# A change to a kernel

A Trainium2 kernel in Tile for eight cores. Each change is traced through the code before it is run; then its result is given, and at the end why.

## The inputs

From the reference program:

~~~python
kernel_name = 'mk_vit_tower_d1_tok_img4096_r4_a9e5e8'
~~~

The reference program's inputs, by name, type and shape, before any split over the cores:

~~~text
x: bfloat16 [32, 64, 64, 2]
L0_tok_A_abslog: bfloat16 [64, 64]
L0_tok_A_phase: bfloat16 [64, 64]
L0_attn_Wq: bfloat16 [1024, 4096]
L0_attn_Wk: bfloat16 [1024, 1024]
L0_attn_Wv: bfloat16 [1024, 1024]
L0_attn_Wo: bfloat16 [4096, 1024]
L0_ffn_gate_w: bfloat16 [8, 1024]
L0_ffn_base_w: bfloat16 [1024, 1024]
L0_ffn_base_b: bfloat16 [1024]
L0_ffn_lora_A: bfloat16 [8, 16, 1024]
L0_ffn_lora_B: bfloat16 [8, 1024, 16]
~~~

## The kernel

This version passes the check below.

~~~python
import math
import ml_dtypes
import numpy as np
from concourse import mybir
from concourse.kernels.custom_comms.mesh import (
    tile_mesh_allgather_device,
    tile_mesh_alltoall_device,
)
BF = mybir.dt.bfloat16
F32 = mybir.dt.float32
ALU = mybir.AluOpType
ACT = mybir.ActivationFunctionType
AX = mybir.AxisListType
GROUP = [list(range(8))]
CORES = ("core_a", "core_b", "hbm")
TWO_PI = 2.0 * math.pi
ROUND = 1.5 * 2.0**23
GCLAMP = 80.0
def input_shard_spec():
    return {
        "x": (None, CORES, None, None),
        "L0_tok_A_abslog": (CORES, None),
        "L0_tok_A_phase": (CORES, None),
    }
def _tables():
    p = np.arange(128)
    t = p % 64
    c = {}
    c["ident"] = np.eye(128)
    same = (p[:, None] // 64) == (p[None, :] // 64)
    tri = (t[:, None] <= t[None, :]).astype(np.float64) - (t[:, None] <= 31)
    c["tri"] = np.where(same, tri, 0.0)
    half = np.arange(64)
    inv = 1.0 / 10000.0 ** (2.0 * half / 128)
    fr = t[:, None] * inv[None, :]
    cos, sin = np.cos(fr), np.sin(fr)
    c["cosk"] = np.concatenate([cos, cos], 1)
    c["sink"] = np.concatenate([-sin, sin], 1)
    s = 1.0 / math.sqrt(128.0)
    c["cosq"] = c["cosk"] * s
    c["sinq"] = c["sink"] * s
    col = np.arange(64)
    valid = col[None, :] <= t[:, None]
    c["madd"] = np.tile(np.where(valid, 0.0, -1e30), (1, 4))
    c["m01"] = np.where(valid, 1.0, 0.0)
    c["ones"] = np.full((128, 128), 1.0 / 1024)
    names = ["ident", "tri", "cosk", "sink", "cosq", "sinq", "madd", "m01", "ones"]
    pos, at = {}, 0
    for n in names:
        pos[n] = (at, at + c[n].shape[1])
        at += c[n].shape[1]
    bf = np.concatenate([c[n] for n in names], 1).astype(ml_dtypes.bfloat16)
    mult = np.concatenate([np.arange(128), 128 * np.arange(8), 128 * np.arange(8)])
    off = np.zeros((128, 144))
    lo, hi = slice(0, 64), slice(64, 128)
    off[lo, 0:128], off[hi, 0:128] = 0.25, 0.0
    off[lo, 128:136], off[hi, 128:136] = 0.25, 0.5
    off[lo, 136:144], off[hi, 136:144] = 0.5, 0.75
    f = off.astype(np.float32)
    bd = np.zeros((8, 8, 144))
    for h in range(8):
        bd[h, h] = mult
    return bf, pos, f, bd.reshape(8, 1152).astype(ml_dtypes.bfloat16)
def kernel(tc, ins, outs):
    nc = tc.nc
    out = outs[0]
    bf_np, pos, f_np, bd_np = _tables()
    cb_d = nc.inline_tensor(bf_np, name="cb_table")
    bd_d = nc.inline_tensor(bd_np, name="bd_table")
    cf_d = nc.inline_tensor(f_np, name="cf_table")
    x_d, al_d, ph_d = ins["x"], ins["L0_tok_A_abslog"], ins["L0_tok_A_phase"]
    wq_d, wk_d, wv_d, wo_d = (ins["L0_attn_W" + n] for n in "qkvo")
    gw_d, bw_d, bb_d = ins["L0_ffn_gate_w"], ins["L0_ffn_base_w"], ins["L0_ffn_base_b"]
    la_d, lb_d = ins["L0_ffn_lora_A"], ins["L0_ffn_lora_B"]
    V, S, G, T = nc.vector, nc.scalar, nc.gpsimd, nc.tensor
    def after(inst, *earlier):
        for e in earlier:
            tc.add_manual_dep(
                inst.ins,
                e.ins.name,
                mybir.DependencyInfo(mybir.DependencyClass.NoSync, mybir.DependencyReason.DATA),
                reason="engine order",
            )
        return inst
    with tc.sbuf_pool(name="main", bufs=1) as mp, tc.psum_pool(name="ps", bufs=1) as pp:
        def bank(tag, bufs=1, dt=F32):
            return pp.tile([128, 512 if dt == F32 else 1024], dt, tag=tag, bufs=bufs, name=tag)
        mm_ps = lambda name="mm": bank("mm", 2)
        tr_ps = lambda name="tr": bank("tr", 1, BF)
        sa_ps = lambda name="sa": bank("sa")
        pt_ps = lambda name="pt": bank("pt")
        ot_ps = lambda name="ot": bank("ot")
        ac_ps = lambda name="ac": bank("ac", 2)
        NLE = "natural_log_exp_and_others"
        S.preload_act_table_set(NLE)
        ring = tc.sbuf_pool(name="ring", bufs=5)
        wp = ring.__enter__()
        tokp = tc.sbuf_pool(name="tokp", bufs=1)
        kp = tokp.__enter__()
        NID = 128
        cb = mp.tile([128, bf_np.shape[1]], BF, name="cb")
        al = kp.tile([8, 2, 2, 64], BF, name="al")
        bd = kp.tile([8, 1152], BF, name="bd")
        xs = kp.tile([128, 2, 128], BF, name="xs")
        cf = kp.tile([128, 144], F32, name="cf")
        for w, src in enumerate((al_d, ph_d)):
            nc.sync.dma_start(
                out=al[:, w], in_=src[:, :].unsqueeze(1).broadcast_to([8, 2, 64])
            )
        nc.scalar.dma_start(out=bd[:], in_=bd_d[:, :])
        idt = mp.tile([128, 128], BF, name="idt")
        nc.scalar.dma_start(out=idt[:], in_=cb_d[:, 0:NID])
        nc.sync.dma_start(
            out=xs[:], in_=x_d[:, :, :, :].rearrange("(a c) h n r -> (c h) a (n r)", a=2)
        )
        nc.sync.dma_start(out=cf[:], in_=cf_d[:, :])
        cst = {n: cb[:, a:b] for n, (a, b) in pos.items()}
        ident = idt[:]
        if True:
            def wchunk(src, gate=None, pool=None, tag="w"):
                w = (pool or wp).tile([128, 4096], BF, tag=tag, name=tag)
                v = w[:].rearrange("p (a n) -> p a n", a=src.shape[1])
                if gate is not None:
                    G.tensor_copy(w[0:1, 0:1], gate)
                nc.sync.dma_start(out=v, in_=src)
                return v
            rows = lambda d, n: d[n * 512 : (n + 1) * 512, :].rearrange("(k p) n -> p k n", p=128)
            cols = lambda d, n: d[:, n * 512 : (n + 1) * 512].rearrange("(k p) n -> p k n", p=128)
            bw = [wchunk(rows(bw_d, n)) for n in range(2)]
            nc.sync.dma_start(out=cb[:], in_=cb_d[:, :])
            la = kp.tile([128, 1024], BF, name="la")
            nc.sync.dma_start(out=la[:], in_=la_d[:, :, :].rearrange("e r d -> (e r) d"))
            gw = kp.tile([8, 1024], BF, name="gw")
            nc.sync.dma_start(out=gw[:], in_=gw_d[:, :])
            lb = kp.tile([128, 8, 8, 16], BF, name="lb")
            nc.sync.dma_start(out=lb[:], in_=lb_d[:, :, :].rearrange("e (p k) r -> p e k r", k=8))
            wk = [wchunk(cols(wk_d, 0))]
            lbk = kp.tile([128, 8, 8, 16], BF, name="lbk")
            G.tensor_copy(lbk[:].rearrange("p k e r -> p e k r"), lb[:])
            aps = ot_ps("aps")
            for w in range(2):
                T.matmul(
                    aps[:, 8 * w : 8 * w + 8],
                    lhsT=al[:, w].rearrange("h d n -> h (d n)"),
                    rhs=ident[0:8, 0:8],
                    start=True,
                    stop=True,
                )
            HB = ((0, 3), (3, 6), (6, 8))
            def outer(w, h0, h1, ps):
                T.matmul(
                    ps[:, 0 : (h1 - h0) * 144],
                    lhsT=al[:, w].rearrange("h d n -> h (d n)"),
                    rhs=bd[:, h0 * 144 : h1 * 144],
                    start=True,
                    stop=True,
                )
                return ps[:, 0 : (h1 - h0) * 144].rearrange("p (h k) -> p h k", k=144)
            mag_ps = [outer(0, *HB[i], p) for i, p in enumerate((ac_ps(), ac_ps(), sa_ps()))]
            ang_ps = [outer(1, *HB[i], p) for i, p in enumerate((mm_ps(), mm_ps(), pp.tile([128, 512], F32, tag="tr", name="trf")))]
            ang = kp.tile([128, 8, 144], F32, name="ang")
            rnd = kp.tile([128, 8, 144], F32, name="rnd")
            mag = kp.tile([128, 8, 144], F32, name="mag")
            tab = kp.tile([128, 8, 144], BF, name="tab")
            sm = kp.tile([128, 12, 2, 8], F32, name="sm")
            apt = kp.tile([128, 2, 8], F32, name="apt")
            s3 = lambda k: sm[:, k]
            V.tensor_copy(apt[:], aps[:, 0:16].rearrange("p (w h) -> p w h", w=2))
            V.tensor_scalar(s3(0)[:, 0], apt[:, 1], 1.0 / TWO_PI, 0.25, op0=ALU.mult, op1=ALU.add)
            V.tensor_scalar(s3(0)[:, 1], apt[:, 1], 1.0 / TWO_PI, None, op0=ALU.mult)
            V.tensor_scalar(s3(1), s3(0), ROUND, ROUND, op0=ALU.add, op1=ALU.subtract)
            V.tensor_tensor(s3(0), s3(0), s3(1), op=ALU.subtract)
            eA = kp.tile([128, 8], F32, name="eA")
            exps = [S.activation(eA[:], apt[:, 0], ACT.Exp)]
            for i, (h0, h1) in enumerate(HB):
                exps.append(S.activation(mag[:, h0:h1], mag_ps[i], ACT.Exp))
            sins = [after(S.activation(s3(2), s3(0), ACT.Sin, scale=TWO_PI), *exps)]
            for i, (h0, h1) in enumerate(HB):
                V.scalar_tensor_tensor(
                    ang[:, h0:h1],
                    ang_ps[i],
                    1.0 / TWO_PI,
                    cf[:].unsqueeze(1).broadcast_to([128, h1 - h0, 144]),
                    op0=ALU.mult,
                    op1=ALU.add,
                )
                V.tensor_scalar(rnd[:, h0:h1], ang[:, h0:h1], ROUND, ROUND, op0=ALU.add, op1=ALU.subtract)
                V.tensor_tensor(ang[:, h0:h1], ang[:, h0:h1], rnd[:, h0:h1], op=ALU.subtract)
                sins.append(after(S.activation(rnd[:, h0:h1], ang[:, h0:h1], ACT.Sin, scale=TWO_PI), *exps))
                G.tensor_tensor(tab[:, h0:h1], mag[:, h0:h1], rnd[:, h0:h1], op=ALU.mult)
            nle = after(S.preload_act_table_set(NLE), *sins)
            V.tensor_scalar(s3(3)[:, 1], s3(0)[:, 1], TWO_PI, None, op0=ALU.mult)
            V.tensor_copy(s3(3)[:, 0], apt[:, 0])
            V.tensor_tensor(s3(4), s3(3), s3(3), op=ALU.mult)
            V.tensor_tensor(s3(5)[:, 0], s3(4)[:, 0], s3(4)[:, 1], op=ALU.add)
            V.reciprocal(s3(5)[:, 1], s3(5)[:, 0])
            V.scalar_tensor_tensor(
                s3(6), s3(3), 2.0, s3(5)[:, 1].unsqueeze(1).broadcast_to([128, 2, 8]), op0=ALU.mult, op1=ALU.mult
            )
            b2 = lambda ap: ap.unsqueeze(1).broadcast_to([128, 2, 8])
            V.tensor_tensor(s3(7), s3(2), b2(eA[:]), op=ALU.mult)
            V.tensor_scalar(s3(7)[:, 0], s3(7)[:, 0], -1.0, None, op0=ALU.add)
            V.tensor_tensor(s3(8), s3(7), b2(s3(6)[:, 0]), op=ALU.mult)
            V.tensor_tensor(s3(9), s3(7), b2(s3(6)[:, 1]), op=ALU.mult)
            V.tensor_tensor(s3(10)[:, 0], s3(8)[:, 0], s3(9)[:, 1], op=ALU.add)
            V.tensor_tensor(s3(10)[:, 1], s3(8)[:, 1], s3(9)[:, 0], op=ALU.subtract)
            xd = kp.tile([128, 2, 2, 2, 64], BF, name="xd")
            for r in range(2):
                src = xs[:].rearrange("p a (n r) -> p a r n", r=2)[:, :, r, :]
                G.tensor_copy(xd[:, r], src.unsqueeze(2).broadcast_to([128, 2, 2, 64]))
            cr = bank("pt")
            for r in range(2):
                for a in range(2):
                    k = (2 * r + a) * 128
                    T.matmul(
                        cr[:, k : k + 128],
                        lhsT=xd[:, r, a].rearrange("p d n -> p (d n)"),
                        rhs=ident,
                        start=True,
                        stop=True,
                    )
            crs = kp.tile([128, 2, 8, 32], BF, name="crs")
            for r in range(2):
                S.copy(crs[:, r], cr[:, 256 * r : 256 * r + 256].rearrange("p (c h) -> p h c", h=8))
            pq = kp.tile([128, 3, 8, 2, 8], F32, name="pq")
            pab = kp.tile([128, 2, 8, 8], BF, name="pab")
            w1 = kp.tile([128, 8, 8, 32], BF, name="w1")
            w2 = kp.tile([128, 8, 8, 32], BF, name="w2")
            send = kp.tile([128, 8, 256], BF, name="send")
            sv = send[:].rearrange("p s (h j c) -> p h j s c", h=8, j=8)
            for i, (h0, h1) in enumerate(HB):
                n = h1 - h0
                t2 = tab[:, h0:h1, 128:144].rearrange("p h (w j) -> p h w j", w=2)
                dd = lambda k: s3(10)[:, k, h0:h1].unsqueeze(2).broadcast_to([128, n, 16]).rearrange("p h (w j) -> p h w j", w=2)
                V.tensor_tensor(pq[:, 0, h0:h1], t2, dd(0), op=ALU.mult)
                V.tensor_tensor(pq[:, 1, h0:h1], t2, dd(1), op=ALU.mult)
                V.tensor_tensor(pab[:, 0, h0:h1], pq[:, 0, h0:h1, 0], pq[:, 1, h0:h1, 1], op=ALU.add)
                V.tensor_tensor(pab[:, 1, h0:h1], pq[:, 0, h0:h1, 1], pq[:, 1, h0:h1, 0], op=ALU.subtract)
                for k, dst in ((0, w1), (1, w2)):
                    eng = G if i == 2 and k == 1 else V
                    eng.tensor_tensor(
                        dst[:, h0:h1],
                        crs[:, k, h0:h1].unsqueeze(2).broadcast_to([128, n, 8, 32]),
                        pab[:, k, h0:h1].unsqueeze(3).broadcast_to([128, n, 8, 32]),
                        op=ALU.mult,
                    )
            for q in range(4):
                hp = mm_ps("hp")
                for k in range(2):
                    h = 2 * q + k
                    o = hp[:, 256 * k : 256 * k + 256]
                    for i, w in enumerate((w1, w2)):
                        T.matmul(o, lhsT=tab[:, h, 0:128], rhs=w[:, h].rearrange("p j c -> p (j c)"), start=i == 0, stop=i == 1)
                    i4 = o.rearrange("p (j s c) -> p j s c", j=8, s=8)
                    (V.tensor_copy if k == 0 else S.copy)(sv[:, h], i4)
            rec = mp.tile([128, 8, 256], BF, name="rec")
            tile_mesh_alltoall_device(tc, rec[:], send[:], replica_groups=GROUP)
            rv = rec[:].rearrange("p r (h j c) -> p (r h) j c", h=8, j=8)
            rj = rec[:].rearrange("p r (h j c) -> p j (r h) c", h=8, j=8)
            stat = sa_ps("stat")
            mu, e2 = stat[:, 0:256], stat[:, 256:512]
            v3 = lambda ap: ap.rearrange("p (h c) -> p h c", c=4)
            sq = kp.tile([128, 8, 256], BF, name="sq")
            hT = mp.tile([128, 8, 4, 64], BF, name="hT")
            xT = mp.tile([128, 8, 4, 64], BF, name="xT")
            epst = mp.tile([128, 1], F32, name="epst")
            V.memset(epst[:], 1e-5)
            sqv = sq[:].rearrange("p r (h j c) -> p j (r h) c", h=8, j=8)
            S.square(sq[:, 0:3], rec[:, 0:3])
            V.tensor_tensor(sq[:, 3:8], rec[:, 3:8], rec[:, 3:8], op=ALU.mult)
            for j in range(8):
                T.matmul(v3(mu), lhsT=cst["ones"], rhs=rj[:, j], start=j == 0, stop=j == 7)
            for j in range(8):
                T.matmul(v3(e2), lhsT=cst["ones"], rhs=sqv[:, j], start=j == 0, stop=j == 7)
            mus = kp.tile([128, 2, 256], F32, name="mus")
            rstd = kp.tile([128, 256], F32, name="rstd")
            S.copy(mus[:, 0], mu)
            hc = kp.tile([128, 8, 4, 64], BF, name="hc")
            V.tensor_tensor(mus[:, 1], mus[:, 0], mus[:, 0], op=ALU.mult)
            V.tensor_tensor(mus[:, 1], e2, mus[:, 1], op=ALU.subtract)
            V.tensor_scalar(mus[:, 1], mus[:, 1], 0.0, None, op0=ALU.max)
            after(S.activation(rstd[:], mus[:, 1], ACT.Ln, bias=epst[:]), nle)
            rsb = kp.tile([128, 4, 64], BF, name="rsb")
            S.activation(rsb[:].rearrange("p c h -> p h c"), v3(rstd[:]), ACT.Exp, scale=-0.5)
            for tt in range(2):
                cs = slice(2 * tt, 2 * tt + 2)
                for j in range(0, 8, 4):
                    V.tensor_tensor(
                        hc[:, j : j + 4, cs, :].rearrange("p j c h -> p j h c"),
                        rj[:, j : j + 4, :, cs],
                        v3(mus[:, 0])[:, :, cs].unsqueeze(1).broadcast_to([128, 4, 64, 2]),
                        op=ALU.subtract,
                    )
                for j in range(0, 8, 4):
                    V.tensor_tensor(
                        xT[:, j : j + 4, cs, :],
                        hc[:, j : j + 4, cs, :],
                        rsb[:, cs, :].unsqueeze(1).broadcast_to([128, 4, 2, 64]),
                        op=ALU.mult,
                    )
            wt_ps = lambda: pp.tile([128, 1024], BF, tag="ac", bufs=2, name="wt")
            baseT = mp.tile([128, 8, 1024], BF, name="baseT")
            for i in range(2):
                for j in range(0, 8, 2):
                    t = wt_ps()
                    for k in range(2):
                        for o in range(4):
                            T.transpose(
                                t[:, (4 * k + o) * 128 : (4 * k + o) * 128 + 128],
                                bw[i][:, o, (j + k) * 128 : (j + k) * 128 + 128],
                                ident,
                            )
                    S.copy(baseT[:, j : j + 2, 512 * i : 512 * i + 512], t[:].rearrange("p (j o) -> p j o", j=2))
            laT = mp.tile([128, 8, 136], BF, name="laT")
            t = wt_ps()
            for j in range(8):
                T.transpose(t[:, j * 128 : j * 128 + 128], la[:, j * 128 : j * 128 + 128], ident)
            S.copy(laT[:, :, 0:128], t[:].rearrange("p (j e) -> p j e", j=8))
            t = wt_ps()
            for j in range(8):
                T.transpose(t[:, j * 8 : j * 8 + 8], gw[:, j * 128 : j * 128 + 128], ident[0:8, 0:8])
            S.copy(laT[:, :, 128:136], t[:, 0:64].rearrange("p (j e) -> p j e", j=8))
            lbT = mp.tile([128, 1024], BF, name="lbT")
            t = wt_ps()
            for j in range(8):
                T.transpose(t[:, j * 128 : j * 128 + 128], lbk[:, j].rearrange("p e r -> p (e r)"), ident)
            S.copy(lbT[:].rearrange("p (d k) -> p k d", k=8), t[:].rearrange("p (k d) -> p k d", k=8))
            xl = lambda j, tt: xT[:, j, 2 * tt : 2 * tt + 2, :].rearrange("p c h -> p (c h)")
            gate = rec[0:1, 0, 0:1]
            bias = mp.tile([128, 1024], BF, name="bias")
            wv = [wchunk(cols(wv_d, 0), gate)]
            nc.sync.dma_start(out=bias[:], in_=bb_d[:].unsqueeze(0).broadcast_to([128, 1024]))
            for j in range(8):
                G.tensor_copy(hT[:, j].rearrange("p c h -> p h c"), rj[:, j])
            tokp.__exit__(None, None, None)
            wop = tc.sbuf_pool(name="wop", bufs=1, reuse_waits="tile")
            wo_pool = wop.__enter__()
            workp = tc.sbuf_pool(name="workp", bufs=1, reuse_waits="tile")
            kw = workp.__enter__()
            def proj(ps, w, tt):
                for j in range(8):
                    T.matmul(ps[:], lhsT=xl(j, tt), rhs=w[:, j, :], start=j == 0, stop=j == 7)
            def bc(ap, n):
                return ap.unsqueeze(1).broadcast_to([128, n, 128])
            def rope(dst, src, cos, sin, tmp, eng):
                V.tensor_tensor(dst, src, bc(cos, 4), op=ALU.mult)
                V.tensor_tensor(
                    tmp.rearrange("p h (w d) -> p h w d", w=2),
                    src.rearrange("p h (w d) -> p h w d", w=2)[:, :, ::-1, :],
                    sin.rearrange("p (w d) -> p w d", w=2).unsqueeze(1).broadcast_to([128, 4, 2, 64]),
                    op=ALU.mult,
                )
                eng.tensor_tensor(dst, dst, tmp, op=ALU.add)
            def work(shape, dt, name, bufs=2):
                return kw.tile(shape, dt, tag=name, bufs=bufs, name=name)
            Vn = mp.tile([128, 2, 1024], BF, name="Vn")
            kT = mp.tile([128, 8, 2, 2, 128], BF, name="kT")
            eG = mp.tile([128, 2, 1024], BF, name="eG")
            b4 = lambda ap, n: ap.unsqueeze(2).broadcast_to([128, 4, n])
            def feature_softmax(ps):
                qb = work([128, 4, 128], BF, "qb", 4)
                S.copy(qb[:].rearrange("p h d -> p (h d)"), ps[:])
                nm = work([128, 4], F32, "nm", 4)
                Z = work([128, 4], F32, "Z", 4)
                rZ = work([128, 4], F32, "rZ", 4)
                E = work([128, 4, 128], BF, "E", 3)
                V.tensor_reduce(nm[:], qb[:], axis=AX.X, op=ALU.max, negate=True)
                for h in range(4):
                    S.activation(E[:, h, :], qb[:, h, :], ACT.Exp, bias=nm[:, h : h + 1], accum_out=Z[:, h : h + 1])
                V.reciprocal(rZ[:], Z[:])
                G.tensor_tensor(E[:], E[:], b4(rZ[:], 128), op=ALU.mult)
                return qb, E
            def keys(n, tr):
                for tt in range(2):
                    ps = mm_ps("kps")
                    proj(ps, wk[n], tt)
                    kb, E = feature_softmax(ps)
                    kb2 = kb[:].rearrange("p h d -> p (h d)")
                    kf = work([128, 512], F32, "kf", 1)
                    na = work([128, 512], F32, "na", 1)
                    S.activation(na[:], kb2, ACT.Abs)
                    S.activation(na[:], na[:], ACT.Exp, scale=-1.0)
                    S.activation(kf[:], na[:], ACT.Ln, bias=1.0)
                    gg = work([128, 512], BF, "gg", 1)
                    V.scalar_tensor_tensor(gg[:], kb2, 0.0, kf[:], op0=ALU.min, op1=ALU.subtract)
                    gp = sa_ps("gp")
                    T.matmul(gp[:], lhsT=cst["tri"], rhs=gg[:], start=True, stop=True)
                    gc = work([128, 512], F32, "gc", 1)
                    V.tensor_scalar(gc[:], gp[:], GCLAMP * 16, -GCLAMP * 16, op0=ALU.min, op1=ALU.max)
                    S.activation(eG[:, tt, n * 512 : n * 512 + 512], gc[:], ACT.Exp, scale=1.0 / 16)
                    en = work([128, 4, 128], BF, "en", 1)
                    S.activation(en[:].rearrange("p h d -> p (h d)"), gc[:], ACT.Exp, scale=-1.0 / 16)
                    kt = work([128, 8, 128], BF, "qr", 3)
                    tmp = work([128, 4, 128], BF, "tmp", 2)
                    V.tensor_tensor(kt[:, 4:8, :], E[:], en[:], op=ALU.mult)
                    rope(kt[:, 0:4, :], kb[:], cst["cosk"], cst["sink"], tmp[:], G)
                    t = tr()
                    for h in range(8):
                        T.transpose(t[:, h * 128 : h * 128 + 128], kt[:, h, :], ident)
                    V.tensor_copy(
                        kT[:, 4 * n : 4 * n + 4, :, tt, :],
                        t[:].rearrange("p (w h s) -> p h w s", w=2, h=4),
                    )
            def values(n):
                for tt in range(2):
                    ps = mm_ps("vps")
                    proj(ps, wv[n], tt)
                    S.copy(Vn[:, tt, n * 512 : n * 512 + 512], ps[:])
            keys(0, wt_ps)
            values(0)
            oT = mp.tile([128, 32, 2, 64], BF, name="oT")
            wo = []
            acc0 = [ac_ps(), ac_ps()]
            def resid(acc, tt):
                for n in range(2):
                    for j in range(4):
                        T.matmul(
                            acc[n][:, j * 128 : j * 128 + 128],
                            lhsT=hT[:, 4 * n + j, 2 * tt : 2 * tt + 2, :].rearrange("p c h -> p (c h)"),
                            rhs=ident,
                            start=j == 0,
                            stop=False,
                            skip_group_check=True,
                        )
            def outproj(acc, o, g):
                for k in range(4):
                    for n in range(2):
                        T.matmul(
                            acc[n][:],
                            lhsT=o[:, k].rearrange("p c t -> p (c t)"),
                            rhs=wo[g][:, k, n * 512 : n * 512 + 512],
                            start=False,
                            stop=g == 7 and k == 3,
                            skip_group_check=True,
                        )
            resid(acc0, 0)
            for g in range(8):
                if g == 2:
                    keys(1, tr_ps)
                    values(1)
                wq = wchunk(cols(wq_d, g), gate if g < 3 else None)
                if g == 0:
                    wk.append(wchunk(cols(wk_d, 1), gate))
                    wv.append(wchunk(cols(wv_d, 1), gate))
                wo.append(wchunk(rows(wo_d, g), gate if g < 2 else None, wo_pool, "wo%d" % g))
                for tt in range(2):
                    ps = mm_ps("qps")
                    proj(ps, wq, tt)
                    qb, E = feature_softmax(ps)
                    qr = work([128, 8, 128], BF, "qr", 3)
                    tmp = work([128, 4, 128], BF, "tmp", 2)
                    V.tensor_tensor(
                        qr[:, 4:8, :], E[:], bc(eG[:, tt, g * 128 : g * 128 + 128], 4), op=ALU.mult
                    )
                    rope(qr[:, 0:4, :], qb[:], cst["cosq"], cst["sinq"], tmp[:], G)
                    t = tr_ps()
                    for h in range(8):
                        T.transpose(t[:, h * 128 : h * 128 + 128], qr[:, h, :], ident)
                    qT = work([128, 2, 2, 4, 64], BF, "qT", 2)
                    t5 = t[:].rearrange("p (w h c s) -> p w c h s", w=2, h=4, c=2)
                    for w in range(2):
                        V.tensor_copy(qT[:, w], t5[:, w])
                    sa = sa_ps()
                    T.matmul(sa[:, 0:256], lhsT=ident, rhs=cst["madd"], start=True, stop=False, skip_group_check=True)
                    for w in range(2):
                        for c in range(2):
                            for pr in range(2):
                                k = w * 256 + (pr * 2 + c) * 64
                                T.matmul(
                                    sa[:, k : k + 64],
                                    lhsT=qT[:, w, c, 2 * pr : 2 * pr + 2, :].rearrange("p h s -> p (h s)"),
                                    rhs=kT[:, g, w, tt, 64 * c : 64 * c + 64],
                                    start=False,
                                    stop=True,
                                    skip_group_check=True,
                                )
                    s4 = sa[:, 0:256].rearrange("p (k s) -> p k s", k=4)
                    a4 = sa[:, 256:512].rearrange("p (k s) -> p k s", k=4)
                    ns = work([128, 4], F32, "ns", 4)
                    Zs = work([128, 4], F32, "Zs", 4)
                    rs = work([128, 4], F32, "rs", 4)
                    P = work([128, 4, 64], BF, "P", 2)
                    M = work([128, 4, 64], BF, "M", 2)
                    V.tensor_reduce(ns[:], s4, axis=AX.X, op=ALU.max, negate=True)
                    for k in range(4):
                        S.activation(P[:, k, :], s4[:, k, :], ACT.Exp, bias=ns[:, k : k + 1], accum_out=Zs[:, k : k + 1])
                    V.scalar_tensor_tensor(
                        M[:], a4, 3e38, cst["m01"].unsqueeze(1).broadcast_to([128, 4, 64]), op0=ALU.min, op1=ALU.mult
                    )
                    V.reciprocal(rs[:], Zs[:])
                    G.tensor_tensor(P[:], P[:], b4(rs[:], 64), op=ALU.mult)
                    V.tensor_tensor(M[:], M[:], P[:], op=ALU.add)
                    ot = [ot_ps()[:, 0:256], pt_ps()[:]]
                    pt = ot[1][:, 0:128].bitcast(BF)
                    ot[1] = ot[1][:, 256:512]
                    for pr in range(2):
                        T.transpose(
                            pt[:, pr * 128 : pr * 128 + 128], M[:, 2 * pr : 2 * pr + 2].rearrange("p c s -> p (c s)"), ident
                        )
                    MT = work([128, 256], BF, "MT", 2)
                    V.tensor_copy(MT[:], pt)
                    for c in range(2):
                        T.matmul(
                            ot[c],
                            lhsT=Vn[64 * c : 64 * c + 64, tt, g * 128 : g * 128 + 128],
                            rhs=MT[64 * c : 64 * c + 64, :],
                            start=True,
                            stop=True,
                        )
                    ov = work([128, 4, 2, 64], BF, "ov", 3)[:] if tt == 0 else oT[:, 4 * g : 4 * g + 4]
                    for c in range(2):
                        S.mul(ov[:, :, c, :], ot[c].rearrange("p (h t) -> p h t", h=4), 0.5)
                    if tt == 0:
                        outproj(acc0, ov, g)
            workp.__exit__(None, None, None)
            workp = tc.sbuf_pool(name="workf", bufs=1, reuse_waits="tile")
            kw = workp.__enter__()
            h2 = kw.tile([128, 2, 1024], F32, name="h2")
            x2T = kw.tile([128, 2, 8, 128], BF, name="x2T")
            for tt in range(2):
                if tt == 0:
                    acc = acc0
                else:
                    acc = [mm_ps(), mm_ps()]
                    resid(acc, 1)
                    for g in range(8):
                        outproj(acc, oT[:, 4 * g : 4 * g + 4], g)
                st = work([128, 2, 6], F32, "st", 2)
                for n in range(2):
                    V.bn_stats(st[:, n, :], acc[n][:])
                mv = work([128, 2], F32, "mv", 2)
                V.bn_aggr(mv[:], st[:])
                rs2 = work([128, 2], F32, "rs2", 2)
                S.activation(rs2[:, 0:1], mv[:, 1:2], ACT.Ln, bias=epst[:])
                S.activation(rs2[:, 0:1], rs2[:, 0:1], ACT.Exp, scale=-0.5)
                x2 = work([128, 1024], BF, "x2", 2)
                for n in range(2):
                    V.tensor_scalar(
                        x2[:, n * 512 : n * 512 + 512], acc[n][:], mv[:, 0:1], rs2[:, 0:1], op0=ALU.subtract, op1=ALU.mult
                    )
                    V.tensor_tensor(
                        h2[:, tt, n * 512 : n * 512 + 512], acc[n][:], bias[:, n * 512 : n * 512 + 512], op=ALU.add
                    )
                t = tr_ps()
                for j in range(8):
                    T.transpose(t[:, j * 128 : j * 128 + 128], x2[:, j * 128 : j * 128 + 128], ident)
                S.copy(x2T[:, tt].rearrange("p j t -> p (j t)"), t[:])
                lw = ot_ps("lw")
                for j in range(8):
                    T.matmul(lw[:, 0:136], lhsT=x2T[:, tt, j, :], rhs=laT[:, j, :], start=j == 0, stop=j == 7)
                lg = work([128, 8], F32, "lg", 2)
                V.tensor_copy(lg[:], lw[:, 128:136])
                m8 = work([128, 8], F32, "m8", 2)
                V.max(m8[:], lg[:])
                sel = work([128, 8], F32, "sel", 2)
                V.tensor_scalar(sel[:], lg[:], m8[:, 1:2], None, op0=ALU.is_ge)
                nmx = work([128, 2], F32, "nmx", 2)
                V.tensor_scalar(nmx[:, 0:1], m8[:, 0:1], -1.0, None, op0=ALU.mult)
                ex = work([128, 8], F32, "ex", 2)
                S.activation(ex[:], lg[:], ACT.Exp, bias=nmx[:, 0:1])
                wz = work([128, 8], F32, "wz", 2)
                V.tensor_tensor(wz[:], ex[:], sel[:], op=ALU.mult)
                V.reduce_sum(nmx[:, 1:2], wz[:], axis=AX.X)
                V.reciprocal(nmx[:, 0:1], nmx[:, 1:2])
                V.tensor_scalar(wz[:], wz[:], nmx[:, 0:1], 2.0, op0=ALU.mult, op1=ALU.mult)
                low = work([128, 8, 16], BF, "low", 2)
                V.tensor_tensor(
                    low[:], lw[:, 0:128].rearrange("p (e r) -> p e r", e=8), wz[:].unsqueeze(2).broadcast_to([128, 8, 16]), op=ALU.mult
                )
                t = pt_ps()[:].bitcast(BF)
                T.transpose(t[:, 0:128], low[:].rearrange("p e r -> p (e r)"), ident)
                lowT = work([128, 128], BF, "lowT", 2)
                V.tensor_copy(lowT[:], t[:, 0:128])
                fo = work([128, 1024], BF, "fo", 2)
                acc = [ac_ps(), ac_ps()] if tt == 0 else [mm_ps(), mm_ps()]
                for n in range(2):
                    for j in range(8):
                        T.matmul(
                            acc[n][:], lhsT=x2T[:, tt, j, :], rhs=baseT[:, j, n * 512 : n * 512 + 512], start=j == 0, stop=False
                        )
                    T.matmul(acc[n][:], lhsT=lowT[:], rhs=lbT[:, n * 512 : n * 512 + 512], start=False, stop=True)
                    V.tensor_tensor(
                        fo[:, n * 512 : n * 512 + 512], acc[n][:], h2[:, tt, n * 512 : n * 512 + 512], op=ALU.add
                    )
                for n in range(2):
                    every = wp.tile([128, 8, 512], BF, tag="w", name="every")
                    tile_mesh_allgather_device(
                        tc, every[:], fo[:, n * 512 : n * 512 + 512], "R p f -> S p R f", replica_groups=GROUP
                    )
                    nc.sync.dma_start(
                        out=out[:, :, n * 512 : n * 512 + 512].rearrange("(r t c) h d -> t (c h) r d", r=8, t=2)[tt],
                        in_=every[:],
                    )
        workp.__exit__(None, None, None)
        wop.__exit__(None, None, None)
        ring.__exit__(None, None, None)
~~~

## The check

Each version is built for the chip and then run in the instruction-level simulator with its race detector on. The run must end, and the outputs must be finite and agree with the reference within bounds. A version can fail by a data race, a semaphore race, a deadlock, NaN or inf, wrong values, a read of memory that it has not written, or a refusal by the build. The simulator fills memory that was never written with NaN and refuses most reads of bytes that still belong to an earlier tile. Tile gives a tile its slot at its first write; tiles of one tag take their slots in the order in which the code first writes them, while other ready work may be reordered; a deadlock over slots is found when the kernel is built.

## Change 1, to the kernel above

~~~diff
--- before.py
+++ after.py
@@ -2,10 +2,9 @@
 import ml_dtypes
 import numpy as np
 from concourse import mybir
-from concourse.kernels.custom_comms.mesh import (
-    tile_mesh_allgather_device,
-    tile_mesh_alltoall_device,
-)
+from concourse.kernels.custom_comms.mesh import tile_mesh_alltoall_device
+from concourse.kernels.custom_comms.operand import get_peer_info
+from concourse.libnrt import PhysicalAddress, logical_to_physical_core_id
 BF = mybir.dt.bfloat16
 F32 = mybir.dt.float32
 ALU = mybir.AluOpType
@@ -327,9 +326,11 @@
             S.copy(lbT[:].rearrange("p (d k) -> p k d", k=8), t[:].rearrange("p (k d) -> p k d", k=8))
             xl = lambda j, tt: xT[:, j, 2 * tt : 2 * tt + 2, :].rearrange("p c h -> p (c h)")
             gate = rec[0:1, 0, 0:1]
-            bias = mp.tile([128, 1024], BF, name="bias")
+            bias = mp.tile([1, 1024], BF, name="bias")
+            one = mp.tile([1, 128], BF, name="one")
+            V.memset(one[:], 1.0)
             wv = [wchunk(cols(wv_d, 0), gate)]
-            nc.sync.dma_start(out=bias[:], in_=bb_d[:].unsqueeze(0).broadcast_to([128, 1024]))
+            nc.sync.dma_start(out=bias[:], in_=bb_d[:].unsqueeze(0))
             for j in range(8):
                 G.tensor_copy(hT[:, j].rearrange("p c h -> p h c"), rj[:, j])
             tokp.__exit__(None, None, None)
@@ -515,8 +516,8 @@
             workp.__exit__(None, None, None)
             workp = tc.sbuf_pool(name="workf", bufs=1, reuse_waits="tile")
             kw = workp.__enter__()
-            h2 = kw.tile([128, 2, 1024], F32, name="h2")
             x2T = kw.tile([128, 2, 8, 128], BF, name="x2T")
+            fos, pieces = [], [(tt, n) for tt in range(2) for n in range(2)]
             for tt in range(2):
                 if tt == 0:
                     acc = acc0
@@ -534,17 +535,24 @@
                 S.activation(rs2[:, 0:1], mv[:, 1:2], ACT.Ln, bias=epst[:])
                 S.activation(rs2[:, 0:1], rs2[:, 0:1], ACT.Exp, scale=-0.5)
                 x2 = work([128, 1024], BF, "x2", 2)
+                V.scalar_tensor_tensor(rs2[:, 1:2], mv[:, 0:1], -1.0, rs2[:, 0:1], op0=ALU.mult, op1=ALU.mult)
+                V.tensor_scalar(x2[:, 0:512], acc[0][:], mv[:, 0:1], rs2[:, 0:1], op0=ALU.subtract, op1=ALU.mult)
+                S.activation(x2[:, 512:1024], acc[1][:], ACT.Identity, scale=rs2[:, 0:1], bias=rs2[:, 1:2])
                 for n in range(2):
-                    V.tensor_scalar(
-                        x2[:, n * 512 : n * 512 + 512], acc[n][:], mv[:, 0:1], rs2[:, 0:1], op0=ALU.subtract, op1=ALU.mult
-                    )
-                    V.tensor_tensor(
-                        h2[:, tt, n * 512 : n * 512 + 512], acc[n][:], bias[:, n * 512 : n * 512 + 512], op=ALU.add
+                    T.matmul(
+                        acc[n][:],
+                        lhsT=one[:],
+                        rhs=bias[:, n * 512 : n * 512 + 512],
+                        start=False,
+                        stop=False,
+                        skip_group_check=True,
                     )
                 t = tr_ps()
                 for j in range(8):
                     T.transpose(t[:, j * 128 : j * 128 + 128], x2[:, j * 128 : j * 128 + 128], ident)
-                S.copy(x2T[:, tt].rearrange("p j t -> p (j t)"), t[:])
+                xf = x2T[:, tt].rearrange("p j t -> p (j t)")
+                V.tensor_copy(xf[:, 0:512], t[:, 0:512])
+                S.copy(xf[:, 512:1024], t[:, 512:1024])
                 lw = ot_ps("lw")
                 for j in range(8):
                     T.matmul(lw[:, 0:136], lhsT=x2T[:, tt, j, :], rhs=laT[:, j, :], start=j == 0, stop=j == 7)
@@ -572,25 +580,55 @@
                 lowT = work([128, 128], BF, "lowT", 2)
                 V.tensor_copy(lowT[:], t[:, 0:128])
                 fo = work([128, 1024], BF, "fo", 2)
-                acc = [ac_ps(), ac_ps()] if tt == 0 else [mm_ps(), mm_ps()]
+                fos.append(fo)
                 for n in range(2):
                     for j in range(8):
                         T.matmul(
-                            acc[n][:], lhsT=x2T[:, tt, j, :], rhs=baseT[:, j, n * 512 : n * 512 + 512], start=j == 0, stop=False
+                            acc[n][:],
+                            lhsT=x2T[:, tt, j, :],
+                            rhs=baseT[:, j, n * 512 : n * 512 + 512],
+                            start=False,
+                            stop=False,
+                            skip_group_check=True,
                         )
-                    T.matmul(acc[n][:], lhsT=lowT[:], rhs=lbT[:, n * 512 : n * 512 + 512], start=False, stop=True)
-                    V.tensor_tensor(
-                        fo[:, n * 512 : n * 512 + 512], acc[n][:], h2[:, tt, n * 512 : n * 512 + 512], op=ALU.add
-                    )
                 for n in range(2):
-                    every = wp.tile([128, 8, 512], BF, tag="w", name="every")
-                    tile_mesh_allgather_device(
-                        tc, every[:], fo[:, n * 512 : n * 512 + 512], "R p f -> S p R f", replica_groups=GROUP
-                    )
-                    nc.sync.dma_start(
-                        out=out[:, :, n * 512 : n * 512 + 512].rearrange("(r t c) h d -> t (c h) r d", r=8, t=2)[tt],
-                        in_=every[:],
-                    )
+                    T.matmul(
+                        acc[n][:],
+                        lhsT=lowT[:],
+                        rhs=lbT[:, n * 512 : n * 512 + 512],
+                        start=False,
+                        stop=True,
+                        skip_group_check=True,
+                    )
+                    o, i = fo[:, n * 512 : n * 512 + 512], acc[n][:]
+                    (V.tensor_copy(o, i) if n == 0 else S.copy(o, i))
+            every = [wp.tile([128, 8, 512], BF, tag="w", name="every") for _ in pieces]
+            with tc.collective(replica_groups=GROUP, shared_outs=[e[:] for e in every], sems=len(pieces)) as cc:
+                for arm in tc.SwitchCoreId([mybir.EngineType.Pool]):
+                    rank = arm.logical % 8
+                    base = arm.logical - rank
+                    at = lambda r: PhysicalAddress.from_phys(
+                        logical_to_physical_core_id(base + r, arm.node_id_4), node_id=arm.node_id_4
+                    )
+                    to = get_peer_info(arm.pa, at(0))
+                    for (tt, n), e, sem in zip(pieces, every, cc.sems):
+                        cc.remote_dma(
+                            e[:, rank, :],
+                            fos[tt][:, n * 512 : n * 512 + 512],
+                            remote_sem=sem,
+                            pid=to.peer_pid,
+                            routing_id=to.peer_routing_id,
+                            dma_engine_mask=to.peer_dma_mask,
+                        )
+                    if rank == 0:
+                        total = sum(get_peer_info(at(r), at(0)).peer_dma_mask.bit_count() for r in range(8))
+                        for e, sem in zip(every, cc.sems):
+                            cc.wait_inc(sem, total, acquire=[e[:]])
+            for (tt, n), e in zip(pieces, every):
+                nc.sync.dma_start(
+                    out=out[:, :, n * 512 : n * 512 + 512].rearrange("(r t c) h d -> t (c h) r d", r=8, t=2)[tt],
+                    in_=e[:],
+                )
         workp.__exit__(None, None, None)
         wop.__exit__(None, None, None)
         ring.__exit__(None, None, None)
~~~

### Trace

1. The hunks in order.
- Imports: `tile_mesh_allgather_device` goes; `get_peer_info`, `PhysicalAddress` and `logical_to_physical_core_id` arrive.
- `bias` becomes [1, 1024], and `one` [1, 128] with a VectorE memset is added in `main`.
- `h2` goes; `fos` and `pieces` arrive.
- Half of `x2` moves to ScalarE through `ACT.Identity`, and a `rs2[:, 1:2]` write is added. The bias goes into `acc` by a K=1 matmul.
- The `x2T` copy is split between VectorE and ScalarE.
- The FFN matmuls accumulate into the same `acc` banks, with no new `ac_ps()`/`mm_ps()` tiles.
- Four allgathers become one `tc.collective` with four semaphores, whose `remote_dma` calls all go to rank 0. Four output DMAs follow.

2. Bias operands. `one` is [1,128] on partition 0 and `bias` is [1,512] on partition 0, both bf16. K=1, M=128, N=512 gives one full bank of output. `one` is written by `V.memset(one[:], 1.0)` and `bias` by the sync DMA, both before their reads in dependency order. The operands are legal.

3. Does the accumulation in `acc` survive? For tt=0, `resid(acc0, 0)` starts with j=0 and start=True, which clears the bank's bits. Columns 128..511 then find clear bits and overwrite. `outproj` adds 32 times over all 512 columns, so every bit is set. The Trainium skill's PSUM page states that VectorE and ScalarE accesses leave the bits alone and that `last_mm` has no effect. The bias matmul with start=False therefore adds, then eight base matmuls add, then the lora matmul adds. The sum is hidden + bias + base + lora, the same as `h2` plus the old `acc`. For tt=1 the `mm` banks follow the same course. No start=True falls in those banks in between: `t`, `lw` and `pt` use the tags `tr`, `ot` and `pt`. The values hold.

4. Does the bias reach the statistics or `x2`? `V.bn_stats`, `V.tensor_scalar` on acc[0] and `S.activation` on acc[1] are all traced before the bias matmuls. Those matmuls write the same tiles, so a write-after-read dependency holds them back. The normalised rows see the hidden state without bias, as before. A ScalarE read of acc[1] beside a VectorE read of acc[0] touches two different banks, so there is no collision.

5. Identity arithmetic. `rs2[:, 1:2]` = mean × (−1) × rstd, and Identity gives rstd·x − mean·rstd, matching (x − mean)·rstd. `rs2` column 1 is written by VectorE after `rs2[:, 0:1]` from ScalarE, which is a tracked order. Identity is one of the cheap functions that the ScalarE page places in every table set, so the Ln and Exp neighbours need no different set.

6. The split `x2T` copy has both engines reading one `tr` bank. Tile serialises two engines on one bank within a tensor. Columns 0..511 are j=0..3 and 512..1023 are j=4..7. Both halves are covered.

7. Slots. `fo` has bufs=2 and two are kept in `fos`, one per tt, so they fit. The tag `w` has five slots and four `every` tiles are live together; older tiles in them are weight chunks whose last readers are projections already traced. For PSUM, tt=0 holds both `ac` slots to the end of its pass and nothing later asks for `ac`; tt=1 holds both `mm` slots likewise. No cycle over slots appears. `main` grows by 256 bytes for `one`, and `workf` shrinks by the 8 KiB of `h2`. The attention phase is the fullest: main about 62.5 KB, ring 40,960, wop 65,536, workp about 34.6 KB. That is near 203,600 bytes against about 212,992, with some 9 KB spare.

8. Semaphore counts. Each arm issues four sends, piece k on `cc.sems[k]`, with `dma_engine_mask=to.peer_dma_mask`. Rank 0 waits for `total`, the sum over r=0..7 of the bit counts of masks from `at(r)` to `at(0)`. If each engine in the mask posts one increment, the count matches sends from r=0 through r=7, the self-send included. The per-engine increment of `remote_dma` lies in library code that is not printed; nothing printed contradicts it. There is one semaphore per piece, so no two pieces share a count.

9. Who writes `every` on each core? On rank 0, trip r=0 writes `e[:, 0, :]` by self-send, r=3 writes `e[:, 3, :]`, and r=7 writes `e[:, 7, :]`. All eight slices are filled and `wait_inc(sem, total, acquire=[e[:]])` precedes the output read. On rank 3 the destination is `to = get_peer_info(arm.pa, at(0))`, so its slice lands in core 0's SBUF. No arm sends to rank 3. The same holds for ranks 1 to 7: no line writes any byte of their `every`.

10. Do those cores read it? The output loop is outside both the arm and `if rank == 0`: `nc.sync.dma_start(out=..., in_=e[:])` runs on all eight cores. On core 3 the first one reads 128 × 8 × 512 elements from a `w` slot whose last contents are a weight chunk. The removed `tile_mesh_allgather_device` had filled that tile on each core, and its wait covered this read. Here cores 1 to 7 have neither data nor a wait.

11. Could declaring `shared_outs=[e[:] for e in every]` make the bytes readable? It can give the tile its slot at build, since the program is common to the cores, but it moves no data. The read on cores 1 to 7 remains one of memory that the new tile never received. Whether the simulator treats the declaration as a change of owner, and whether only core 0's `out` is compared, cannot be seen in the printed lines. If both hold, the version could end cleanly; if only ownership changes, cores 1 to 7 hold stale weights or NaN in `out`.

12. Weighing. The arithmetic, banks, slots and space close. The one open fault is certain on every schedule: seven cores read four `every` tiles that no send fills. The check refuses most reads of bytes still belonging to an earlier tile, and that would be met at the first output DMA on such a core, before any comparison. The forecast is a refused read, with some chance of a pass if only core 0 counts.

Verdict before the run: it reads memory that it has not written, or goes out of bounds (chance of passing: 36 in 100).

### Result

The version read memory that it had not written, or went out of bounds.

~~~text
concourse.bass_interp.WorkerFailure: Worker process crashed during simulation: 2 (exit code 1)
Worker 2 raised RuntimeError: Attempt to read data for sbuf tensor every_2233 (id: 377) accessed memory that's potentially conflicting with
- w_1197 (line 120, id: 195)
~~~

## Trying a fix

Steps 9 and 10 found it: Worker 2's `every_2233` (id 377) was read over `w_1197` (line 120, id 195), because only `at(0)` receives. Each core writes the whole `out`, so a repair must fill and await `every` everywhere; restricting the output DMA would leave seven outputs unwritten.

~~~diff
--- before.py
+++ after.py
@@ -611,18 +611,18 @@
                         logical_to_physical_core_id(base + r, arm.node_id_4), node_id=arm.node_id_4
                     )
-                    to = get_peer_info(arm.pa, at(0))
+                    peers = [get_peer_info(arm.pa, at(r)) for r in range(8)]
                     for (tt, n), e, sem in zip(pieces, every, cc.sems):
-                        cc.remote_dma(
-                            e[:, rank, :],
-                            fos[tt][:, n * 512 : n * 512 + 512],
-                            remote_sem=sem,
-                            pid=to.peer_pid,
-                            routing_id=to.peer_routing_id,
-                            dma_engine_mask=to.peer_dma_mask,
-                        )
-                    if rank == 0:
-                        total = sum(get_peer_info(at(r), at(0)).peer_dma_mask.bit_count() for r in range(8))
-                        for e, sem in zip(every, cc.sems):
-                            cc.wait_inc(sem, total, acquire=[e[:]])
+                        for to in peers:
+                            cc.remote_dma(
+                                e[:, rank, :],
+                                fos[tt][:, n * 512 : n * 512 + 512],
+                                remote_sem=sem,
+                                pid=to.peer_pid,
+                                routing_id=to.peer_routing_id,
+                                dma_engine_mask=to.peer_dma_mask,
+                            )
+                    total = sum(get_peer_info(at(r), at(rank)).peer_dma_mask.bit_count() for r in range(8))
+                    for e, sem in zip(every, cc.sems):
+                        cc.wait_inc(sem, total, acquire=[e[:]])
             for (tt, n), e in zip(pieces, every):
                 nc.sync.dma_start(
~~~

Every rank now receives eight disjoint slices per piece, and its output DMA waits for the announced count. Four semaphores and the single collective stay; SBUF and PSUM totals do not change. Each core now issues 32 sends instead of four. The open risks are the increment per engine of `remote_dma` and masks that differ between pairs; the totals follow the same masks, so a pass is more likely than not. Chance of passing: 69 in 100.

The patched version passed the check.

The run confirms that eight filled and awaited slices per piece remove the refused read, in the simulator alone, as the patched version was not run on a chip. The patch cures the fault but gives up the gather to one rank: 32 sends per core replace four. "A repair must fill and await `every` everywhere" is too strong: storing on rank 0 alone also ends the read, and no printed line says whether the other outputs are compared.

## Why change 1 failed

The rule that decides is in the stated check: the simulator refuses most reads of bytes that still belong to an earlier tile, and the message shows that it refused this one. A declaration in `shared_outs`, or a wait for a count, puts no data into a tile; only a write into that core's copy, its own or a peer's, does.

Before the change `tile_mesh_allgather_device` delivered all slices to each core, so the same output DMA was safe there.

On a chip the seven cores would load stale weight bytes and store them into their `out`. Whether that harms the result depends on whether `out` is shared or compared per core, which the printed code does not settle.

The trace in hindsight. The forecast was right. Steps 9 and 10 decided it. The message settles the first of step 11's doubts: `shared_outs` did not make the bytes readable. Whether only core 0's `out` is compared stays open.

Step 8 rested on library code not printed, as it said. The patched version uses the same formula with `at(rank)` in place of `at(0)`, and its pass agrees with one increment per engine in the mask. Step 7's total near 203,600 bytes is itemised by pool but not by tile, and the message does not bear on it; the patched version keeps every allocation.

Step 10 is false in one phrase, that cores 1 to 7 have no wait. A read after the join waits for the largest count that any arm announces, and the join pads the other cores up to it. Those cores therefore pass the wait without having received any data, so step 10's main point, the missing data, stands.

To carry over. When an allgather is replaced by sends to one rank, check that every later read of the receive buffer runs only on the rank that receives, or that each other core's copy is written too.
